# A change to a kernel

A Trainium2 kernel in raw Bass. Each change is traced through the code before it is run; then its result is given, and at the end why.

## The inputs

From the reference program:

~~~python
kernel_name = 'mk_conv_preact_d2_conv_nchw256_r4_9e6244'
_drawn_inputs = setup_inputs
def setup_inputs(seed: int=0):
    np.random.seed(seed)
    _w = jnp.asarray
    def _rec_inputs():
        import jax
        import jax.numpy as jnp
        _gk = jax.random.key(seed)
        x = -0.000125 + 0.9999 * jax.random.normal(jax.random.fold_in(_gk, 1), (2, 64, 64, 64), jnp.float32)
        return x
    x = _rec_inputs()
    def _L0_conv_setup():
        import jax, jax.numpy as jnp
        import numpy as np
        B, N, D = (2, 64, 64)
        key = jax.random.key(seed)
        ks = jax.random.split(key, 9)
        s = 1.0 / np.sqrt(D)
        return {'pair_repr': jax.random.normal(ks[0], (B, N, N, D), dtype=jnp.float32), 'Wa': jax.random.uniform(ks[1], (D, D), jnp.float32, -s, s), 'ba': jax.random.uniform(ks[2], (D,), jnp.float32, -s, s), 'Wb': jax.random.uniform(ks[3], (D, D), jnp.float32, -s, s), 'bb': jax.random.uniform(ks[4], (D,), jnp.float32, -s, s), 'Wg': jax.random.uniform(ks[5], (D, D), jnp.float32, -s, s), 'bg': jax.random.uniform(ks[6], (D,), jnp.float32, -s, s), 'Wo': jax.random.uniform(ks[7], (D, D), jnp.float32, -s, s), 'bo': jax.random.uniform(ks[8], (D,), jnp.float32, -s, s)}
    _L0_conv_all = _L0_conv_setup()
    _L0_conv_in = {k: v for k, v in _L0_conv_all.items() if k in ('Wa', 'ba', 'Wb', 'bb', 'Wg', 'bg', 'Wo', 'bo')}
    del _L0_conv_all
    def _L1_conv_setup():
        import jax, jax.numpy as jnp
        import numpy as np
        from jax import lax
        B, C, H, W = (8, 64, 32, 32)
        KS = 4
        key = jax.random.key(seed)
        x = jax.random.normal(key, (B, C, H, W), dtype=jnp.float32)
        k1 = jnp.array([1.0, 3.0, 3.0, 1.0], dtype=jnp.float32)
        k2 = jnp.outer(k1, k1)
        k2 = k2 / k2.sum() * 4.0
        filt = jnp.broadcast_to(k2[None, None, :, :], (C, 1, KS, KS)).astype(jnp.float32)
        return {'x': x, 'filt': filt}
    _L1_conv_all = _L1_conv_setup()
    _L1_conv_in = {k: v for k, v in _L1_conv_all.items() if k in ('filt',)}
    del _L1_conv_all
    return {'x': x, 'L0_conv_Wa': _L0_conv_in['Wa'], 'L0_conv_ba': _L0_conv_in['ba'], 'L0_conv_Wb': _L0_conv_in['Wb'], 'L0_conv_bb': _L0_conv_in['bb'], 'L0_conv_Wg': _L0_conv_in['Wg'], 'L0_conv_bg': _L0_conv_in['bg'], 'L0_conv_Wo': _L0_conv_in['Wo'], 'L0_conv_bo': _L0_conv_in['bo'], 'L1_conv_filt': _L1_conv_in['filt']}
def setup_inputs(seed=0):
    import zlib
    import numpy as np
    out = dict(_drawn_inputs(seed))
    spreads = {}
    factors = {}
    for name, (base, spread) in spreads.items():
        noise = np.random.default_rng([zlib.crc32(name.encode()), seed]).standard_normal(out[name].shape)
        drawn = base * np.exp(spread * noise) if base else spread * noise
        out[name] = jnp.asarray(drawn.astype(out[name].dtype))
    for name, factor in factors.items():
        out[name] = (out[name] * factor).astype(out[name].dtype)
    return out
~~~

## The kernel

This version passes the check below. Lines that stand in the diff are not repeated here, as marked.

~~~python
import numpy as np
import concourse.bass as bass
from concourse import mybir
from contextlib import ExitStack
WAVES = 4
ROWS = 8
CH = 4
TAPS = 16
def place():
    p = np.arange(128)
    return p // 8 % 2, p // 16, p % 8
# ... lines 12 to 21 stand in the diff
    weights = np.zeros((128, 3, 128), np.float32)
    for n, m in enumerate((Wb, Wg, Wo)):
        weights[:64, n, :64] = m
        weights[64:, n, 64:] = m
    cols = np.tile(np.stack([ba[order], bg], axis=1), (2, 1))
    rows = np.tile(np.concatenate([bb, bo])[None, :], (128, 1))
    t, c, q = place()
    channel = 16 * np.arange(WAVES)[None, :] + (2 * c + t)[:, None]
    taps = filt.reshape(64, TAPS)[channel].reshape(128, WAVES * TAPS)
    return [wa, weights.reshape(128, 384), cols, rows, taps]
def preact_pair_mix_blur(nc, x, params, out):
    fp32 = mybir.dt.float32
    ALU = mybir.AluOpType
    ACT = mybir.ActivationFunctionType
    B, C, H, D = x.shape
    UNITS = 2 * WAVES
    LAST = WAVES - 1
    EPS = 1e-5
    def slab_view(image, w, b):
        return image[b, 16 * w:16 * w + 16, :, :].rearrange("c (q r) d -> (c q) (r d)", r=ROWS)
    ctx = ExitStack()
    with ctx:
        def sb(name, shape):
            return ctx.enter_context(nc.sbuf_tensor(name, shape, fp32))
        def pb(name, shape):
            return ctx.enter_context(nc.psum_tensor(name, shape, fp32))
# ... lines 48 to 55 stand in the diff
        bo = brow[:, D:2 * D].rearrange("p (n d) -> p n d", n=1)
        ftap = ftap.rearrange("p (w a b) -> p w a b", w=WAVES, a=4)
        xs = sb("xs", [128, WAVES, 2, ROWS, D])
        gn = sb("gn", [128, WAVES, ROWS, 2, D])
        xb = sb("xb", [128, WAVES, 2, ROWS, D])
        rt = sb("rt", [128, WAVES, ROWS * 128])
        abd = sb("abd", [128, 2, 2, 2, ROWS * 32])
        bsb = sb("bsb", [128, 2, CH, 128])
        gate = sb("gate", [128, 2, 512])
        zt = sb("zt", [128, WAVES, ROWS * 128])
        x1 = sb("x1", [128, WAVES, 2, ROWS + 1, D + 1])
# ... lines 67 to 84 stand in the diff
        ps_a = pb("ps_a", [128, 2, 512])
        ps_b = pb("ps_b", [128, 512])
        ps_g = pb("ps_g", [128, 512])
        ps_ab = pb("ps_ab", [128, 512])
        ps_o = pb("ps_o", [128, 512])
        ps_s = pb("ps_s", [128, 512])
        masks_in, params_in = sem("masks_in"), sem("params_in")
        xs_in = [[sem(f"xs_in{w}_{b}") for b in range(2)] for w in range(WAVES)]
# ... lines 93 to 99 stand in the diff
        b_done, bsb_ready = sem("b_done"), sem("bsb_ready")
        g_done, gate_ready = sem("g_done"), sem("gate_ready")
        ab_done, zt_ready = sem("ab_done"), sem("zt_ready")
# ... lines 103 to 120 stand in the diff
            return wave.rearrange("p (i r q) -> p i r q", r=ROWS, q=8)[:, :, 4 * n:4 * n + 4, :]
        def by_image(bank):
            return bank[:].rearrange("p (r i q) -> p i r q", r=4, q=8)
        @block.sync
        def _(sp):
            def load(w, b):
                sp.dma_start(xs[:, w, b, :, :].rearrange("p r d -> p (r d)"),
                             slab_view(x, w, b)).then_inc(xs_in[w][b], 16)
            load(0, 0)
            load(0, 1)
            sp.dma_start(par[:, 0:MASKS], params[:, 0:MASKS]).then_inc(masks_in, 16)
            sp.dma_start(par[:, MASKS:], params[:, MASKS:]).then_inc(params_in, 16)
# ... lines 133 to 143 stand in the diff
            own_steps = [0]
            def link(ins):
                own_steps[0] += 1
# ... lines 147 to 202 stand in the diff
            nc.scalar.activation(warm[:], half[:, 0:1], ACT.Sigmoid)
            def transposed_out(w, n):
                act.wait_ge(t_done, 2 * w + n + 1)
                nc.scalar.activation(rows_of(rt[:, w, :], n), by_image(ps_t), ACT.Copy).then_inc(rt_ready, 1)
            def a_out(g):
                act.wait_ge(a_done, g + 1)
                if g >= 2:
                    act.wait_ge(ab_done, g - 1)
                for t in range(2):
                    s = slice(64 * t, 64 * t + 64)
                    last = nc.scalar.activation(abd[s, g % 2, :, t, :], ps_a[s, :, 0:256], ACT.Identity,
                                                bias=bcol[s, 0:1])
                last.then_inc(abd_ready, 1)
            def gate_out(g):
                act.wait_ge(g_done, g + 1)
# ... lines 218 to 232 stand in the diff
                for k in range(2):
                    nc.scalar.activation(prod[:, n % 2, k, :, :], x1[:, w, b, 1:ROWS + 1, k:D + k], ACT.Copy,
                                         scale=coef[:, w, b, k + 2:k + 3]).then_inc(prod_ready, 1)
            transposed_out(0, 0)
            act.wait_ge(params_in, 16)
            act.wait_ge(abd_zeroed, 1)
            for g in range(UNITS):
                w, n = divmod(g, 2)
                a_out(g)
                if n == 1 and w + 1 < WAVES:
# ... lines 243 to 263 stand in the diff
        def _(dve):
            steps = [0]
            def link(ins):
# ... lines 267 to 315 stand in the diff
                if g >= 2:
                    dve.wait_ge(ab_done, g - 1)
                nc.vector.tensor_tensor(
                    bsb[:, g % 2, :, :].rearrange("p c (b l) -> p (c b) l", b=2),
                    ps_b[:].rearrange("p (n l) -> p n l", l=D),
                    bb.broadcast_to([128, 2 * CH, D]), ALU.add).then_inc(bsb_ready, 1)
            def z_out(g):
                w, n = divmod(g, 2)
                dve.wait_ge(gate_ready, g + 1)
                dve.wait_ge(ab_done, g + 1)
                nc.vector.tensor_tensor(images(zt[:, w, :], n), ps_ab[:].rearrange("p (r x) -> p r x", r=ROWS),
                                        gate[:, g % 2, :].rearrange("p (r x) -> p r x", r=ROWS),
                                        ALU.mult).then_inc(zt_ready, 1)
            def x1_out(w, n):
                dve.wait_ge(o_done, 2 * w + n + 1)
# ... lines 331 to 346 stand in the diff
                link(nc.vector.scalar_tensor_tensor(yw, x1[:, LAST, 0, row:ROWS + row, col:D + col],
                                                    taps[:, LAST, k:k + 1], yw, ALU.mult, ALU.add))
            nc.vector.memset(zeros[:], 0.0).then_inc(zeros_set, 1)
            for buf in range(2):
# ... lines 351 to 429 stand in the diff
            def idle_products(n):
# ... lines 431 to 446 stand in the diff
                    pe.wait_ge(gn0_ready, n + 1)
                else:
                    pe.wait_ge(gn_ready, w)
                    pe.wait_ge(rt_ready, 2 * w - 1 + n)
                ps = ps_o if (w, n) == (0, 1) else ps_t
                for r in range(4):
                    last = nc.tensor.transpose(ps[:, 128 * r:128 * r + 128], gn[:, w, 4 * n + r, :, :].rearrange("p b d -> p (b d)"), ident)
                last.then_inc(t_done, 1)
            def product_a(g):
                w, n = divmod(g, 2)
                if g == 0:
                    pe.wait_ge(rt0_dve, 1)
                pe.wait_ge(rt_ready, 2 * w + 1)
                if g >= 1:
                    pe.wait_ge(abd_ready, g)
                cols = rt[:, w, 512 * n:512 * n + 512].rearrange("p (c t j) -> p t c j", c=CH, t=2)
                for b in range(2):
                    for t in range(2):
                        last = nc.tensor.matmul(
                            ps_a[64 * t:64 * t + 64, b, 0:256].rearrange("p (c j) -> p c j", c=CH),
                            W_A[64 * b:64 * b + 64, :], cols[64 * b:64 * b + 64, t, :, :], start=True, stop=True)
                last.then_inc(a_done, 1)
            def product_b(g):
                w, n = divmod(g, 2)
                if g >= 1:
                    pe.wait_ge(bsb_ready, g)
                for c in range(CH):
                    last = nc.tensor.matmul(ps_b[:, 128 * c:128 * c + 128], rt[:, w, 128 * (CH * n + c):128 * (CH * n + c) + 128], W_B,
                                            start=True, stop=True)
                last.then_inc(b_done, 1)
            def product_g(g):
                w, n = divmod(g, 2)
                if g >= 1:
                    pe.wait_ge(gate_ready, g)
                nc.tensor.matmul(ps_g[:].rearrange("p (r i q) -> p r i q", r=ROWS, q=8), W_G,
                                 rt[:, w, 512 * n:512 * n + 512].rearrange("p (i r q) -> p r i q", r=ROWS, q=8),
                                 start=True, stop=True).then_inc(g_done, 1)
            def product_ab(g):
                pe.wait_ge(abd_ready, g + 1)
                pe.wait_ge(bsb_ready, g + 1)
                if g >= 1:
                    pe.wait_ge(zt_ready, g)
                a = abd[:, g % 2, :, :, :].rearrange("p b t (c j) -> p b c t j", c=CH)
                ab = ps_ab[:].rearrange("p (r c t q) -> p c t r q", r=ROWS, t=2, c=CH)
                for c in range(CH):
                    for b in range(2):
                        last = nc.tensor.matmul(ab[64 * b:64 * b + 64, c, :, :, :],
                                                bsb[:, g % 2, c, 64 * b:64 * b + 64],
                                                a[:, b, c, :, :].rearrange("p t (r q) -> p t r q", q=8),
                                                start=True, stop=True)
# ... lines 497 to 574 stand in the diff
    from concourse.bass_utils import run_bass_kernel_spmd as _run
    given = [np.asarray(a) for a in (L0_conv_Wa, L0_conv_ba, L0_conv_Wb, L0_conv_bb, L0_conv_Wg, L0_conv_bg,
                                     L0_conv_Wo, L0_conv_bo, L1_conv_filt)]
    arrays = {
        "x": np.ascontiguousarray(x),
        "params": np.ascontiguousarray(np.concatenate(mask_columns() + parameter_columns(*given), axis=1)),
    }
    nc = _bacc.Bacc("TRN2", target_bir_lowering=False, num_devices=1)
    args = [nc.dram_tensor(n, a.shape, mybir.dt.from_np(a.dtype), kind="ExternalInput").ap()
            for n, a in arrays.items()]
    out = nc.dram_tensor("out", arrays["x"].shape, mybir.dt.float32, kind="ExternalOutput").ap()
    preact_pair_mix_blur(nc, *args, out)
    return _run(nc, [arrays], core_ids=[0]).results[0]["out"]
~~~

## The check

Each version is built for the chip and then run in the instruction-level simulator with its race detector on. The run must end, and the outputs must be finite and agree with the reference within bounds. A version can fail by a data race, a semaphore race, a deadlock, NaN or inf, wrong values, a read of memory that it has not written, or a refusal by the build. The simulator fills memory that was never written with NaN and refuses most reads of bytes that still belong to an earlier tile.

## Change 1, to the kernel above

~~~diff
--- before.py
+++ after.py
@@ -12,10 +12,10 @@
 def mask_columns():
     p = np.arange(128)
     t, c, q = place()
-    minus_average = (c[:, None] == c[None, :]) / -16.0
+    average = (c[:, None] == c[None, :]) / 16.0
     above = (p[:, None] == p[None, :] + 1) & (q[None, :] != 7)
-    minus_last = -np.diag((q == 7).astype(np.float32))
-    return [m.astype(np.float32) for m in (minus_average, np.eye(128), above, minus_last)]
+    minus_last = -(q == 7).astype(np.float32)[:, None]
+    return [m.astype(np.float32) for m in (average, np.eye(128), above, minus_last)]
 def parameter_columns(Wa, ba, Wb, bb, Wg, bg, Wo, bo, filt):
     order = (8 * np.arange(8)[None, :] + np.arange(8)[:, None]).reshape(64)
     wa = np.concatenate([Wa[:, order]] * 2, axis=0)
@@ -48,8 +48,8 @@
         def sem(name):
             return ctx.enter_context(nc.semaphore(name))
         par = sb("par", [128, params.shape[1]])
-        ends = np.cumsum([0, 128, 128, 128, 128, 64, 128, 128, 128, 2, 2 * D, WAVES * TAPS]).tolist()
-        minus_average, ident, above, minus_last, W_A, W_B, W_G, W_O, bcol, brow, ftap = (
+        ends = np.cumsum([0, 128, 128, 128, 1, 64, 128, 128, 128, 2, 2 * D, WAVES * TAPS]).tolist()
+        average, ident, above, minus_last, W_A, W_B, W_G, W_O, bcol, brow, ftap = (
             par[:, a:b] for a, b in zip(ends, ends[1:]))
         MASKS = ends[2]
         bb = brow[:, 0:D].rearrange("p (n d) -> p n d", n=1)
@@ -67,18 +67,21 @@
         x1b = sb("x1b", [128, 2, ROWS, D])
         y = sb("y", [128, WAVES, 2, ROWS, D])
         prod = sb("prod", [128, 2, 2, ROWS, D])
-        part = sb("part", [128, 2 * WAVES, 2, 6])
-        mv = sb("mv", [128, 2 * WAVES, 2, 2])
-        nmu = sb("nmu", [128, 2 * WAVES, 2])
-        second = sb("second", [128, 2 * WAVES, 2])
-        veps = sb("veps", [128, 2 * WAVES, 2])
-        rstd = sb("rstd", [128, 2 * WAVES, 2])
+        part = sb("part", [128, 2, WAVES, 2, 6])
+        mv = sb("mv", [128, 2, WAVES, 2, 2])
+        minus = sb("minus", [128, 2, 2, WAVES, 2])
+        nmu = minus[:, :, 0, :, :]
+        dev = sb("dev", [128, 2, WAVES, 2])
+        square = sb("square", [128, 2, WAVES, 2])
+        veps = sb("veps", [128, 2, WAVES, 2])
+        rstd = sb("rstd", [128, 2, WAVES, 2])
+        mu_last = sb("mu_last", [128, WAVES, 2])
         coef = sb("coef", [128, WAVES, 2, 4])
         beta = sb("beta", [128, WAVES, 2])
         taps = sb("taps", [128, WAVES, 4])
         tsum = sb("tsum", [128, WAVES])
         diag = sb("diag", [128, 4, 128])
-        half = sb("half", [128, 2])
+        half = sb("half", [128, 4])
         warm = sb("warm", [128, 1])
         zeros = sb("zeros", [128, 128])
         ps_t = pb("ps_t", [128, 512])
@@ -93,7 +96,7 @@
         stored = sem("stored")
         half_set, zeros_set, abd_zeroed = sem("half_set"), sem("zeros_set"), sem("abd_zeroed")
         dve_step, pool_step = sem("dve_step"), sem("pool_step")
-        to_stat, stat_done, stat_read = sem("to_stat"), sem("stat_done"), sem("stat_read")
+        to_stat, stat_done, nmu_ready, veps_ready = sem("to_stat"), sem("stat_done"), sem("nmu_ready"), sem("veps_ready")
         rstd_done, gn0_ready, gn_ready, xb_ready = sem("rstd_done"), sem("gn0_ready"), sem("gn_ready"), sem("xb_ready")
         t_done, rt_ready, rt0_dve = sem("t_done"), sem("rt_ready"), sem("rt0_dve")
         a_done, abd_ready = sem("a_done"), sem("abd_ready")
@@ -103,18 +106,26 @@
         o_done, x1_ready = sem("o_done"), sem("x1_ready")
         taps_ready, diag_ready = sem("taps_ready"), sem("diag_ready")
         pad_ready, halo_done, halo_ready = sem("pad_ready"), sem("halo_done"), sem("halo_ready")
+        act_step = sem("act_step")
         coef_ready, base_ready, prod_ready = sem("coef_ready"), sem("base_ready"), sem("prod_ready")
+        right_ready = sem("right_ready")
         add_done, y_dve = sem("add_done"), sem("y_dve")
         last_base, last_sum, beta_ready, last_shift = (
             sem("last_base"), sem("last_sum"), sem("beta_ready"), sem("last_shift"))
         block = ctx.enter_context(nc.Block())
-        STATS = [(0, 0), (0, 1), (1, 0), (1, 1), (2, 0), (2, 1), (4, 0), (4, 1), (3, 0), (3, 1),
-                 (5, 0), (5, 1), (6, 0), (6, 1), (7, 0), (7, 1)]
-        ROOTS = [0, 1, 2, 4, 3, 5, 6, 7]
+        XJOBS = [range(0, 1), range(1, 2), range(2, 4)]
+        X1JOB = len(XJOBS)
         def nth(job, step):
-            return STATS.index((job, step)) + 1
-        def root(job):
-            return ROOTS.index(job) + 1
+            return 2 * job + step + 1
+        def job_of(tile, job):
+            k, ws = (0, XJOBS[job]) if job < X1JOB else (1, range(job - X1JOB, job - X1JOB + 1))
+            cols = tile[:, k, ws.start:ws.stop]
+            return cols.rearrange("p w b -> p (w b)") if len(cols.shape) == 3 else cols.rearrange("p w b s -> p (w b) s")
+        def both_of(job):
+            k, ws = (0, XJOBS[job]) if job < X1JOB else (1, range(job - X1JOB, job - X1JOB + 1))
+            return minus[:, k, :, ws.start:ws.stop, :].rearrange("p s w b -> p s (w b)")
+        def columns(job):
+            return 2 * len(XJOBS[job]) if job < X1JOB else 2
         def images(tile, n):
             return tile.rearrange("p (r x) -> p r x", r=ROWS)[:, :, 64 * n:64 * n + 64]
         def rows_of(wave, n):
@@ -133,11 +144,16 @@
             for w in range(1, WAVES):
                 for b in range(2):
                     load(w, b)
-            for w in range(WAVES):
-                for b in range(2):
-                    sp.wait_ge(y_dve, 2 * w + b + 1)
-                    sp.dma_start(slab_view(out, w, b),
-                                 y[:, w, b, :, :].rearrange("p r d -> p (r d)")).then_inc(stored, 16)
+            def store(w, b):
+                sp.dma_start(slab_view(out, w, b),
+                             y[:, w, b, :, :].rearrange("p r d -> p (r d)")).then_inc(stored, 16)
+            for w in range(LAST):
+                for b in range(2):
+                    sp.wait_ge(add_done, 2 * w + b + 1)
+                    store(w, b)
+            for n, b in enumerate((1, 0)):
+                sp.wait_ge(y_dve, n + 1)
+                store(LAST, b)
             sp.wait_ge(stored, 16 * 2 * WAVES)
         @block.gpsimd
         def _(pool):
@@ -147,56 +163,59 @@
                 ins.then_inc(pool_step, 1)
                 pool.wait_ge(pool_step, own_steps[0])
             def inverse_root(job):
-                pool.wait_ge(stat_read, nth(job, 1))
-                nc.gpsimd.tensor_tensor(rstd[:, job, :], veps[:, job, :], half[:], ALU.pow).then_inc(rstd_done, 1)
-                pool.wait_ge(rstd_done, root(job))
+                pool.wait_ge(veps_ready, job + 1)
+                nc.gpsimd.tensor_tensor(job_of(rstd, job), job_of(veps, job), half[:, 0:columns(job)],
+                                        ALU.pow).then_inc(rstd_done, 1)
             def normalise(w):
                 for b in range(2):
-                    last = nc.gpsimd.tensor_scalar(gn[:, w, :, b, :], xs[:, w, b, :, :], nmu[:, w, b:b + 1],
-                                                   rstd[:, w, b:b + 1], ALU.add, ALU.mult)
+                    last = nc.gpsimd.tensor_scalar(gn[:, w, :, b, :], xs[:, w, b, :, :], nmu[:, 0, w, b:b + 1],
+                                                   rstd[:, 0, w, b:b + 1], ALU.add, ALU.mult)
                 last.then_inc(gn_ready, 1)
             def add_bo(w):
                 for b in range(2):
                     pool.wait_ge(xs_in[w][b], 16)
                     nc.gpsimd.tensor_tensor(xb[:, w, b, :, :], xs[:, w, b, :, :],
                                             bo.broadcast_to([128, ROWS, D]), ALU.add).then_inc(xb_ready, 1)
+            def add_product(w, b, k):
+                n = 2 * w + b
+                pool.wait_ge(prod_ready, 2 * n + k + 1)
+                return nc.gpsimd.tensor_tensor(y[:, w, b, :, :], y[:, w, b, :, :], prod[:, n % 2, k, :, :], ALU.add)
             def add_products(w, b):
-                n = 2 * w + b
-                pool.wait_ge(base_ready, n + 1)
-                for k in range(2):
-                    pool.wait_ge(prod_ready, 2 * n + k + 1)
-                    last = nc.gpsimd.tensor_tensor(y[:, w, b, :, :], y[:, w, b, :, :], prod[:, n % 2, k, :, :], ALU.add)
-                    if k == 0:
-                        link(last)
-                last.then_inc(add_done, 1)
+                pool.wait_ge(right_ready, 2 * w + b + 1)
+                link(add_product(w, b, 0))
+                add_product(w, b, 1).then_inc(add_done, 1)
             nc.gpsimd.memset(half[:], -0.5).then_inc(half_set, 1)
             pool.wait_ge(half_set, 1)
             inverse_root(0)
+            pool.wait_ge(rstd_done, 1)
             pool.wait_ge(params_in, 16)
+            add_bo(0)
             inverse_root(1)
+            pool.wait_ge(rstd_done, 2)
             normalise(1)
-            add_bo(0)
-            inverse_root(2)
-            normalise(2)
             add_bo(1)
             pool.wait_ge(taps_ready, 1)
             for k in range(4):
                 last = nc.gpsimd.tensor_scalar(diag[:, k, :], ident, taps[:, LAST, k:k + 1], 0.0, ALU.mult, ALU.add)
             last.then_inc(diag_ready, 1)
-            inverse_root(4)
+            inverse_root(2)
+            pool.wait_ge(rstd_done, 3)
+            normalise(2)
+            add_bo(2)
+            normalise(3)
+            inverse_root(X1JOB)
+            add_bo(3)
             add_products(0, 0)
-            inverse_root(3)
-            normalise(3)
             add_products(0, 1)
-            add_bo(2)
-            inverse_root(5)
+            inverse_root(X1JOB + 1)
             add_products(1, 0)
-            add_bo(3)
             add_products(1, 1)
-            inverse_root(6)
+            inverse_root(X1JOB + 2)
             add_products(2, 0)
-            add_products(2, 1)
-            inverse_root(7)
+            pool.wait_ge(right_ready, 6)
+            link(add_product(2, 1, 0))
+            inverse_root(X1JOB + 3)
+            add_product(2, 1, 1).then_inc(add_done, 1)
         @block.scalar
         def _(act):
             act.wait_ge(half_set, 1)
@@ -218,15 +237,25 @@
                 if g >= 2:
                     act.wait_ge(zt_ready, g - 1)
                 nc.scalar.activation(gate[:, g % 2, :], ps_g[:], ACT.Sigmoid, bias=bcol[:, 1:2]).then_inc(gate_ready, 1)
-            def halo_out(w):
+            def borders(w):
+                act.wait_ge(nmu_ready, X1JOB + w + 1)
+                nc.scalar.activation(mu_last[:, w, :], nmu[:, 1, w, :], ACT.Copy, scale=minus_last).then_inc(act_step, 1)
+                nc.scalar.activation(x1[:, w, :, :, D],
+                                     nmu[:, 1, w, :].rearrange("p (b r) -> p b r", r=1).broadcast_to([128, 2, ROWS + 1]),
+                                     ACT.Copy, scale=-1.0).then_inc(pad_ready, 1)
+                act.wait_ge(act_step, w + 1)
                 act.wait_ge(halo_done, w + 1)
-                nc.scalar.activation(x1[:, w, :, ROWS, :], ps_o[:, 0:2 * (D + 1)].rearrange("p (b d) -> p b d", b=2),
-                                     ACT.Copy).then_inc(halo_ready, 1)
-            def filter_terms(w, b):
-                n = 2 * w + b
+                below = (ps_b if w == LAST else ps_o)[:, 0:2 * D].rearrange("p (b d) -> p b d", b=2)
+                for b in range(2):
+                    last = nc.scalar.activation(x1[:, w, b, ROWS, 0:D], below[:, b, :], ACT.Identity,
+                                                bias=mu_last[:, w, b:b + 1])
+                last.then_inc(halo_ready, 1)
+            def filter_base(w, b):
                 act.wait_ge(coef_ready, w + 1)
                 nc.scalar.activation(y[:, w, b, :, :], x1[:, w, b, 0:ROWS, 0:D], ACT.Identity,
                                      bias=beta[:, w, b:b + 1], scale=coef[:, w, b, 0:1]).then_inc(base_ready, 1)
+            def filter_products(w, b):
+                n = 2 * w + b
                 if n >= 2:
                     act.wait_ge(add_done, n - 1)
                 act.wait_ge(halo_ready, w + 1)
@@ -243,21 +272,25 @@
                     transposed_out(w + 1, 0)
                     transposed_out(w + 1, 1)
                 if n == 1 and w >= 1:
-                    halo_out(w - 1)
+                    borders(w - 1)
                 gate_out(g)
                 if g >= 3:
-                    filter_terms((g - 3) // 2, (g - 3) % 2)
-            filter_terms(LAST - 1, 1)
+                    filter_base((g - 3) // 2, (g - 3) % 2)
+                if g == UNITS - 1:
+                    filter_base(LAST - 1, 1)
+                if g >= 3:
+                    filter_products((g - 3) // 2, (g - 3) % 2)
+            filter_products(LAST - 1, 1)
             act.wait_ge(x1_ready, 2 * WAVES)
             nc.scalar.activation(y[:, LAST, 0, :, :], x1[:, LAST, 0, 0:ROWS, 0:D], ACT.Copy,
                                  scale=taps[:, LAST, 0:1]).then_inc(last_base, 1)
-            halo_out(LAST)
+            borders(LAST)
             act.wait_ge(halo_ready, WAVES)
             act.wait_ge(add_done, 2 * LAST - 1)
             nc.scalar.activation(prod[:, 0, 0, :, :], x1[:, LAST, 0, 1:ROWS + 1, 0:D], ACT.Copy,
                                  scale=taps[:, LAST, 2:3]).then_inc(last_shift, 1)
             act.wait_ge(beta_ready, 1)
-            for b in range(2):
+            for b in (1, 0):
                 nc.scalar.activation(x1b[:, b, :, :], x1[:, LAST, b, 0:ROWS, 0:D], ACT.Identity,
                                      bias=beta[:, LAST, b:b + 1]).then_inc(last_base, 1)
         @block.vector
@@ -267,49 +300,43 @@
                 steps[0] += 1
                 ins.then_inc(dve_step, 1)
                 dve.wait_ge(dve_step, steps[0])
+            def x_part(w, b):
+                dve.wait_ge(xs_in[w][b], 16)
+                return nc.vector.bn_stats(part[:, 0, w, b, :], xs[:, w, b, :, :].rearrange("p r d -> p (r d)"))
+            def x1_part(w):
+                dve.wait_ge(x1_ready, 2 * w + 2)
+                for b in range(2):
+                    last = nc.vector.bn_stats(part[:, 1, w, b, :], x1[:, w, b, 0:ROWS, 0:D])
+                link(last)
             def aggregate(job):
-                for b in range(2):
-                    last = nc.vector.bn_aggr(mv[:, job, b, :], part[:, job, b, :])
+                for n in range(columns(job)):
+                    last = nc.vector.bn_aggr(job_of(mv, job)[:, n, :], job_of(part, job)[:, n, :])
                 last.then_inc(to_stat, 1)
-            def x_stats(w):
-                for b in range(2):
-                    dve.wait_ge(xs_in[w][b], 16)
-                    last = nc.vector.bn_stats(part[:, w, b, :], xs[:, w, b, :, :].rearrange("p r d -> p (r d)"))
-                link(last)
-                aggregate(w)
-            def x1_stats(w):
-                dve.wait_ge(x1_ready, 2 * w + 2)
-                for b in range(2):
-                    last = nc.vector.bn_stats(part[:, WAVES + w, b, :], x1[:, w, b, 0:ROWS, 0:D])
-                link(last)
-                aggregate(WAVES + w)
             def deviation(job):
+                n = columns(job)
                 dve.wait_ge(stat_done, nth(job, 0))
-                for b in range(2):
-                    last = nc.vector.tensor_scalar(second[:, job, b:b + 1], ps_s[:, b:b + 1], ps_s[:, b:b + 1],
-                                                   mv[:, job, b, 1:2], ALU.mult, ALU.add)
-                last.then_inc(to_stat, 1)
-                nc.vector.tensor_copy(nmu[:, job, :], ps_s[:, 2:4]).then_inc(stat_read, 1)
+                nc.vector.tensor_scalar(both_of(job), ps_s[:, 0:16].rearrange("p (s n) -> p s n", s=2)[:, :, 0:n],
+                                        -1.0, None, ALU.mult).then_inc(nmu_ready, 1)
+                link(nc.vector.tensor_tensor(job_of(dev, job), job_of(mv, job)[:, :, 0], ps_s[:, 0:n], ALU.subtract))
+                nc.vector.tensor_tensor(job_of(square, job), job_of(dev, job), job_of(dev, job),
+                                        ALU.mult).then_inc(to_stat, 1)
             def variance(job):
+                n = columns(job)
                 dve.wait_ge(stat_done, nth(job, 1))
-                nc.vector.tensor_scalar(veps[:, job, :], ps_s[:, 0:2], -1.0, EPS, ALU.mult, ALU.add).then_inc(stat_read, 1)
-            def pad(w):
-                dve.wait_ge(stat_read, nth(WAVES + w, 0))
-                nc.vector.tensor_scalar(x1[:, w, :, 0:ROWS, D],
-                                        nmu[:, WAVES + w, :].rearrange("p (b r) -> p b r", r=1).broadcast_to([128, 2, ROWS]),
-                                        -1.0, None, ALU.mult).then_inc(pad_ready, 1)
+                nc.vector.scalar_tensor_tensor(job_of(veps, job), ps_s[:, 16:16 + n], EPS, both_of(job)[:, 1, :],
+                                               ALU.add, ALU.subtract).then_inc(veps_ready, 1)
             def shift_term(w):
-                nc.vector.scalar_tensor_tensor(beta[:, w, :], nmu[:, WAVES + w, :], tsum[:, w:w + 1],
-                                               rstd[:, WAVES + w, :], ALU.mult, ALU.mult).then_inc(beta_ready, 1)
+                nc.vector.scalar_tensor_tensor(beta[:, w, :], nmu[:, 1, w, :], tsum[:, w:w + 1],
+                                               rstd[:, 1, w, :], ALU.mult, ALU.mult).then_inc(beta_ready, 1)
             def filter_coefs(w):
-                dve.wait_ge(rstd_done, root(WAVES + w))
+                dve.wait_ge(rstd_done, X1JOB + w + 1)
                 nc.vector.tensor_tensor(
                     coef[:, w, :, 1:4],
                     taps[:, w, 1:4].rearrange("p (o k) -> p o k", o=1).broadcast_to([128, 2, 3]),
-                    rstd[:, WAVES + w, :].rearrange("p (b o) -> p b o", o=1).broadcast_to([128, 2, 3]), ALU.mult)
-                nc.vector.tensor_scalar(coef[:, w, :, 0], rstd[:, WAVES + w, :], taps[:, w, 0:1], 1.0, ALU.mult, ALU.add)
-                nc.vector.scalar_tensor_tensor(beta[:, w, :], nmu[:, WAVES + w, :], tsum[:, w:w + 1],
-                                               rstd[:, WAVES + w, :], ALU.mult, ALU.mult).then_inc(coef_ready, 1)
+                    rstd[:, 1, w, :].rearrange("p (b o) -> p b o", o=1).broadcast_to([128, 2, 3]), ALU.mult)
+                nc.vector.tensor_scalar(coef[:, w, :, 0], rstd[:, 1, w, :], taps[:, w, 0:1], 1.0, ALU.mult, ALU.add)
+                nc.vector.scalar_tensor_tensor(beta[:, w, :], nmu[:, 1, w, :], tsum[:, w:w + 1],
+                                               rstd[:, 1, w, :], ALU.mult, ALU.mult).then_inc(coef_ready, 1)
                 dve.wait_ge(coef_ready, w + 1)
             def b_out(g):
                 dve.wait_ge(b_done, g + 1)
@@ -331,16 +358,18 @@
                 if n == 0:
                     dve.wait_ge(xb_ready, 2 * w + 2)
                 rows = slice(4 * n, 4 * n + 4)
+                bank = ps_t if (w, n) == (LAST, 1) else ps_o
                 nc.vector.tensor_tensor(
                     x1[:, w, :, rows, 0:D].rearrange("p b r d -> p r b d"),
-                    ps_o[:].rearrange("p (r b d) -> p r b d", b=2, d=D),
+                    bank[:].rearrange("p (r b d) -> p r b d", b=2, d=D),
                     xb[:, w, :, rows, :].rearrange("p b r d -> p r b d"), ALU.add).then_inc(x1_ready, 1)
             def filter_right(w, b):
                 n = 2 * w + b
-                dve.wait_ge(add_done, n + 1)
+                dve.wait_ge(base_ready, n + 1)
+                dve.wait_ge(pad_ready, w + 1)
                 yw = y[:, w, b, :, :]
                 nc.vector.scalar_tensor_tensor(yw, x1[:, w, b, 0:ROWS, 1:D + 1], coef[:, w, b, 1:2], yw, ALU.mult,
-                                               ALU.add).then_inc(y_dve, 1)
+                                               ALU.add).then_inc(right_ready, 1)
             def last_tap(k):
                 row, col = k // 2, k % 2
                 yw = y[:, LAST, 0, :, :]
@@ -351,79 +380,88 @@
                 nc.vector.memset(abd[0:64, buf, :, 1, :], 0.0)
                 last = nc.vector.memset(abd[64:128, buf, :, 0, :], 0.0)
             last.then_inc(abd_zeroed, 1)
-            x_stats(0)
+            for b in range(2):
+                last = x_part(0, b)
+            link(last)
+            aggregate(0)
             deviation(0)
             variance(0)
-            dve.wait_ge(rstd_done, root(0))
-            dve.wait_ge(stat_read, nth(0, 0))
+            x_part(1, 0)
+            dve.wait_ge(rstd_done, 1)
+            dve.wait_ge(nmu_ready, 1)
             for n in range(2):
                 for b in range(2):
                     last = nc.vector.tensor_scalar(gn[:, 0, 4 * n:4 * n + 4, b, :], xs[:, 0, b, 4 * n:4 * n + 4, :],
-                                                   nmu[:, 0, b:b + 1], rstd[:, 0, b:b + 1], ALU.add, ALU.mult)
+                                                   nmu[:, 0, 0, b:b + 1], rstd[:, 0, 0, b:b + 1], ALU.add, ALU.mult)
                 last.then_inc(gn0_ready, 1)
+            link(x_part(1, 1))
             dve.wait_ge(t_done, 2)
             nc.vector.tensor_copy(rows_of(rt[:, 0, :], 1), by_image(ps_o)).then_inc(rt0_dve, 1)
-            x_stats(1)
+            aggregate(1)
+            x_part(2, 0)
+            deviation(1)
             dve.wait_ge(params_in, 16)
             nc.vector.tensor_copy(taps[:].rearrange("p w (a b) -> p w a b", b=2), ftap[:, :, 1:4:2, 1:4:2])
             nc.vector.tensor_reduce(tsum[:], ftap[:, :, 1:4:2, 1:4:2], mybir.AxisListType.XY, ALU.add).then_inc(taps_ready, 1)
             dve.wait_ge(taps_ready, 1)
             for g in range(UNITS):
                 w, n = divmod(g, 2)
-                if n == 0:
-                    if w >= 1:
-                        x1_out(w - 1, 0)
-                    if w + 1 < WAVES:
-                        deviation(w + 1)
+                if g == 0:
+                    variance(1)
+                    b_out(0)
+                    x_part(2, 1)
+                    x_part(3, 0)
+                    z_out(0)
+                elif g == 1:
+                    link(x_part(3, 1))
+                    b_out(1)
+                    aggregate(2)
+                    z_out(1)
+                elif n == 0:
+                    x1_out(w - 1, 0)
+                    if g == 2:
+                        deviation(2)
                     b_out(g)
-                    if w >= 1:
-                        x1_out(w - 1, 1)
-                    if w + 1 < WAVES:
-                        variance(w + 1)
-                    if w >= 1:
-                        x1_stats(w - 1)
+                    x1_out(w - 1, 1)
+                    if g == 2:
+                        variance(2)
+                    x1_part(w - 1)
+                    aggregate(X1JOB + w - 1)
+                    z_out(g)
                     if g >= 4:
-                        filter_right((g - 4) // 2, 0)
+                        filter_right((g - 4) // 2, 1)
+                else:
+                    deviation(X1JOB + w - 1)
+                    variance(X1JOB + w - 1)
+                    b_out(g)
+                    filter_coefs(w - 1)
                     z_out(g)
-                else:
-                    if w >= 1:
-                        deviation(WAVES + w - 1)
-                        pad(w - 1)
-                    b_out(g)
-                    if w >= 1:
-                        variance(WAVES + w - 1)
-                    if w + 2 < WAVES:
-                        x_stats(w + 2)
-                    if g >= 5:
-                        filter_right((g - 4) // 2, 1)
-                    if w >= 1:
-                        filter_coefs(w - 1)
-                    z_out(g)
+                    filter_right((g - 3) // 2, 0)
+            job = X1JOB + LAST
             x1_out(LAST, 0)
-            filter_right(LAST - 1, 0)
             x1_out(LAST, 1)
-            x1_stats(LAST)
-            deviation(WAVES + LAST)
-            pad(LAST)
+            x1_part(LAST)
+            aggregate(job)
+            filter_right(LAST - 1, 1)
+            deviation(job)
             dve.wait_ge(pad_ready, WAVES)
             dve.wait_ge(last_base, 1)
             last_tap(1)
-            variance(WAVES + LAST)
-            filter_right(LAST - 1, 1)
-            dve.wait_ge(rstd_done, root(WAVES + LAST))
-            shift_term(LAST)
+            variance(job)
             dve.wait_ge(halo_ready, WAVES)
             last_tap(3)
+            dve.wait_ge(rstd_done, job + 1)
+            shift_term(LAST)
+            dve.wait_ge(last_base, 2)
+            dve.wait_ge(last_sum, 1)
+            nc.vector.scalar_tensor_tensor(y[:, LAST, 1, :, :], ps_a[:, 0, :].rearrange("p (r d) -> p r d", d=D),
+                                           rstd[:, 1, LAST, 1:2], x1b[:, 1, :, :], ALU.mult,
+                                           ALU.add).then_inc(y_dve, 1)
             dve.wait_ge(last_shift, 1)
             yw = y[:, LAST, 0, :, :]
             link(nc.vector.tensor_tensor(yw, yw, prod[:, 0, 0, :, :], ALU.add))
-            dve.wait_ge(last_base, 2)
-            nc.vector.scalar_tensor_tensor(yw, yw, rstd[:, WAVES + LAST, 0:1], x1b[:, 0, :, :], ALU.mult,
-                                           ALU.add).then_inc(y_dve, 1)
             dve.wait_ge(last_base, 3)
-            dve.wait_ge(last_sum, 1)
-            nc.vector.scalar_tensor_tensor(y[:, LAST, 1, :, :], ps_a[:, 0, :].rearrange("p (r d) -> p r d", d=D),
-                                           rstd[:, WAVES + LAST, 1:2], x1b[:, 1, :, :], ALU.mult,
+            nc.vector.scalar_tensor_tensor(yw, yw, rstd[:, 1, LAST, 0:1], x1b[:, 0, :, :], ALU.mult,
                                            ALU.add).then_inc(y_dve, 1)
         @block.tensor
         def _(pe):
@@ -431,16 +469,17 @@
                 for _ in range(n):
                     nc.tensor.matmul(ps_g[:, 0:128], zeros[:], zeros[:], start=True, stop=True)
             def stat_product(job, step):
+                n = columns(job)
                 pe.wait_ge(to_stat, nth(job, step))
-                if nth(job, step) > 1:
-                    pe.wait_ge(stat_read, nth(job, step) - 1)
                 if step == 0:
-                    means = mv[:, job, :, 0].rearrange("p (o b) -> p o b", o=1)
-                    nc.tensor.matmul(ps_s[:, 0:4].rearrange("p (o b) -> p o b", o=2), minus_average,
-                                     means.broadcast_to([128, 2, 2]), start=True, stop=False)
-                    nc.tensor.matmul(ps_s[:, 0:2], ident, mv[:, job, :, 0], start=False, stop=True).then_inc(stat_done, 1)
+                    if job >= 1:
+                        pe.wait_ge(veps_ready, job)
+                    nc.tensor.matmul(ps_s[:, 0:16].rearrange("p (s n) -> p s n", s=2)[:, :, 0:n], average,
+                                     job_of(mv, job).rearrange("p n s -> p s n"), start=True,
+                                     stop=True).then_inc(stat_done, 1)
                 else:
-                    nc.tensor.matmul(ps_s[:, 0:2], minus_average, second[:, job, :], start=True,
+                    pe.wait_ge(nmu_ready, job + 1)
+                    nc.tensor.matmul(ps_s[:, 16:16 + n], average, job_of(square, job), start=True,
                                      stop=True).then_inc(stat_done, 1)
             def transposes(w, n):
                 if w == 0:
@@ -497,78 +536,91 @@
                 last.then_inc(ab_done, 1)
             def product_o(w, n):
                 pe.wait_ge(zt_ready, 2 * w + 2)
-                if n == 1:
+                if n == 1 and w < LAST:
                     pe.wait_ge(x1_ready, 2 * w + 1)
-                elif w >= 1:
+                elif n == 0 and w >= 1:
                     pe.wait_ge(halo_ready, w)
+                elif n == 1:
+                    pe.wait_ge(rt_ready, 2 * WAVES - 1)
+                bank = ps_t if (w, n) == (LAST, 1) else ps_o
                 for r in range(4):
-                    last = nc.tensor.matmul(ps_o[:, 128 * r:128 * r + 128],
+                    last = nc.tensor.matmul(bank[:, 128 * r:128 * r + 128],
                                             zt[:, w, 128 * (4 * n + r):128 * (4 * n + r) + 128], W_O,
                                             start=True, stop=True)
                 last.then_inc(o_done, 1)
             def halo(w):
-                pe.wait_ge(x1_ready, 2 * w + 2)
-                pe.wait_ge(pad_ready, w + 1)
-                below = ps_o[:, 0:2 * (D + 1)].rearrange("p (b d) -> p b d", b=2)
-                nc.tensor.matmul(below, above, x1[:, w, :, 0, :], start=True, stop=False)
-                nc.tensor.matmul(below, minus_last,
-                                 nmu[:, WAVES + w, :].rearrange("p (b o) -> p b o", o=1).broadcast_to([128, 2, D + 1]),
-                                 start=False, stop=True).then_inc(halo_done, 1)
-            def last_product(k):
+                pe.wait_ge(x1_ready, 2 * w + (1 if w == LAST else 2))
+                if w == LAST:
+                    pe.wait_ge(bsb_ready, UNITS)
+                below = (ps_b if w == LAST else ps_o)[:, 0:2 * D].rearrange("p (b d) -> p b d", b=2)
+                nc.tensor.matmul(below, above, x1[:, w, :, 0, 0:D], start=True, stop=True).then_inc(halo_done, 1)
+            def last_product(k, rows, cols):
                 row, col = k // 2, k % 2
-                return nc.tensor.matmul(ps_a[:, 0, :].rearrange("p (r d) -> p r d", d=D), diag[:, k, :],
-                                        x1[:, LAST, 1, row:ROWS + row, col:D + col], start=(k == 0), stop=(k == 3))
+                return nc.tensor.matmul(
+                    ps_a[:, 0, :].rearrange("p (r d) -> p r d", d=D)[:, rows, cols], diag[:, k, :],
+                    x1[:, LAST, 1, rows.start + row:rows.stop + row, cols.start + col:cols.stop + col],
+                    start=(k == 0), stop=(k == 2 and rows.stop - rows.start == 1))
             pe.wait_ge(zeros_set, 1)
             idle_products(10)
             pe.wait_ge(masks_in, 16)
             stat_product(0, 0)
             idle_products(2)
             stat_product(0, 1)
-            idle_products(4)
+            idle_products(7)
             transposes(0, 0)
             transposes(0, 1)
+            idle_products(4)
             pe.wait_ge(params_in, 16)
             for g in range(UNITS):
                 w, n = divmod(g, 2)
                 product_a(g)
-                if n == 0:
-                    if w >= 1:
-                        product_o(w - 1, 0)
-                    if w + 1 < WAVES:
-                        stat_product(w + 1, 0)
+                if g == 0:
+                    stat_product(1, 0)
                     product_b(g)
-                    if w >= 1:
-                        product_o(w - 1, 1)
-                    if w + 1 < WAVES:
-                        stat_product(w + 1, 1)
+                    stat_product(1, 1)
                     product_g(g)
                     product_ab(g)
+                elif n == 0:
+                    product_o(w - 1, 0)
+                    if g == 2:
+                        stat_product(2, 0)
+                    product_b(g)
+                    product_o(w - 1, 1)
+                    if g == 2:
+                        stat_product(2, 1)
+                    product_g(g)
+                    product_ab(g)
+                else:
                     if w >= 1:
-                        stat_product(WAVES + w - 1, 0)
-                else:
+                        stat_product(X1JOB + w - 1, 0)
                     if w + 1 < WAVES:
                         transposes(w + 1, 0)
+                    if w >= 1:
+                        stat_product(X1JOB + w - 1, 1)
+                        halo(w - 1)
                     product_b(g)
-                    if w >= 1:
-                        stat_product(WAVES + w - 1, 1)
-                        halo(w - 1)
                     if w + 1 < WAVES:
                         transposes(w + 1, 1)
                     product_g(g)
                     product_ab(g)
+            idle_products(3)
             product_o(LAST, 0)
             product_o(LAST, 1)
+            halo(LAST)
+            every = slice(0, ROWS), slice(0, D)
             pe.wait_ge(diag_ready, 1)
             pe.wait_ge(abd_ready, UNITS)
             pe.wait_ge(x1_ready, 2 * WAVES)
-            last_product(0)
-            stat_product(WAVES + LAST, 0)
-            halo(LAST)
-            last_product(1)
-            stat_product(WAVES + LAST, 1)
+            last_product(0, *every)
+            stat_product(X1JOB + LAST, 0)
+            last_product(1, slice(0, ROWS), slice(0, D - 1))
+            stat_product(X1JOB + LAST, 1)
+            last_product(2, slice(0, ROWS - 1), slice(0, D))
+            pe.wait_ge(pad_ready, WAVES)
+            last_product(1, slice(0, ROWS), slice(D - 1, D))
             pe.wait_ge(halo_ready, WAVES)
-            last_product(2)
-            last_product(3).then_inc(last_sum, 1)
+            last_product(3, *every)
+            last_product(2, slice(ROWS - 1, ROWS), slice(0, D)).then_inc(last_sum, 1)
 def kernel(x, L0_conv_Wa, L0_conv_ba, L0_conv_Wb, L0_conv_bb, L0_conv_Wg, L0_conv_bg, L0_conv_Wo, L0_conv_bo,
            L1_conv_filt):
     import concourse.bacc as _bacc
~~~

### Trace

1. Inventory, in diff order.
 - Masks: `average` is positive, `minus_last` becomes one column, and `ends` has a 1 in its place.
 - Tiles: `part`, `mv`, `minus`/`nmu`, `dev`, `square`, `veps`, `rstd` are indexed by kind and wave. `mu_last` is new and `half` has 4 columns.
 - Semaphores: `nmu_ready` and `veps_ready` replace `stat_read`. `act_step` and `right_ready` are new.
 - Jobs: seven instead of eight, with job 2 covering waves 2 and 3.
 - SP stores wait on `add_done`, and for the last wave on `y_dve`.
 - Pool: new order, and products are added after the right tap.
 - ACT: `borders`, `filter_base`, `filter_products`.
 - DVE: statistics, variance and tail reordered. `x1_out(LAST, 1)` reads `ps_t`.
 - PE: `stat_product` uses `ps_s` 0:16 and 16:16+n, `halo(LAST)` uses `ps_b`, last products are split by range, and there are extra `idle_products` calls, which write `ps_g`.

2. Masks. `MASKS = ends[2]` = 256, so `masks_in` covers `average` and `ident`, while `above` and `minus_last` arrive with `params_in`. `borders` runs on ACT after its `act.wait_ge(params_in, 16)`. The list order in `mask_columns` matches `ends`, so the layout agrees.

3. Statistics shapes. For job 2, `mv[:, 0, 2:4]` is [128,2,2,2], which becomes [128,4,2] and then `p s n` [128,2,4]. The output takes `ps_s` columns 0..3 and 8..11. `both_of` gives [128,2,4]. `half[:, 0:4]` matches `rstd` [128,4]. Algebra: `minus` holds -mean and -mean variance; `veps` = average(dev²) + EPS - (-variance). That is the group variance plus EPS.

4. Statistics counts. `to_stat` rises by aggregate then square in job order 0..6. DVE runs agg0, dev0, agg1, dev1, agg2 (g=1), dev2 and agg3 (g=2), dev3 (g=3), agg4 (g=4), dev4 (g=5), agg5 and dev5 (g=6, 7), then agg6 and dev6. PE follows the same order, so `2 * job + step + 1` holds. Is `ps_s` overwritten while it is read? Step 0 waits `veps_ready` >= job; step 1 waits `to_stat` and `nmu_ready`, and the `dev` operation that reads `ps_s` is linked before `square`. Covered.

5. Unlinked `x_part` calls: each aggregate is preceded by a linked last part (`link(x_part(1, 1))`, `link(x_part(3, 1))`, `link(last)`), and VectorE is a strict FIFO queue. Closed.

6. Pool roots. `rstd_done` reaches 1..7 in job order. `normalise(1)` follows the wait for 2, and `normalise(2)` and `(3)` follow the wait for 3. `gn_ready` 1, 2, 3 serves `transposes` w=1, 2, 3. `filter_coefs(w)` waits X1JOB+w+1 = 4, 5, 6, and the tail waits 7. These match.

7. Possible cycle at g=3? DVE deviation(3) and variance(3) need PE steps 7 and 8. PE `stat_product(3, 0)` needs aggregate 3 (g=2) and `veps_ready` 3. `transposes(2, 0)` needs `gn_ready` 2, which follows Pool root 2. `filter_coefs(0)` needs root 4, which Pool issues after `normalise(3)` and before any products. ACT does `gate_out(3)` before `filter_base(0, 0)`, so `z_out(3)` can finish before `filter_right(0, 0)`. No cycle.

8. Middle and late trips. At g=7 `filter_coefs(2)` needs root 6, behind `add_products(1, 1)`, which needs `right_ready` 4 (DVE g=6) and `prod_ready` 8 (ACT g=6, whose `add_done` 2 is earlier). ACT at g=7 does gate, base(2,0), base(2,1), then products(2,0) with `add_done` 3. Pool gives that before root 6. This too advances.

9. `borders`. The pad column is nmu × -1 = mean, rows 0..8. Bottom row: `above` product plus `mu_last`, which is the mean only where q==7. `act_step` orders `mu_last` before its use as bias. `filter_right` waits `pad_ready` w+1; `filter_products` waits `halo_ready` w+1, later on the same engine. `halo` reads columns 0:D only, apart from the column ACT writes. Closed.

10. Bank reuse. `halo(w)` in `ps_o` follows `x1_ready` 2w+2, and `product_o(w+1, 0)` waits `halo_ready` w+1. `halo(LAST)` in `ps_b` waits `bsb_ready` 8, the last `ps_b` reader. `product_o(LAST, 1)` in `ps_t` waits `rt_ready` 7, and ACT's transposed outputs number exactly 7 (one for wave 0, two for each later wave). All covered.

11. `idle_products(n)` issues `nc.tensor.matmul(ps_g[:, 0:128], zeros[:], zeros[:], ...)` with no wait. The calls before the g loop precede any `product_g`, and PE writes in order, so no reader exists then. The new call `idle_products(3)` stands after the loop and before `product_o(LAST, 0)`. Has ACT finished reading the last `ps_g`? At g=7, `product_g(7)` waits `gate_ready` 7, writes all of `ps_g` and raises `g_done` to 8. ACT's `gate_out(7)` then reads `ps_g[:]` and raises `gate_ready` to 8.

12. What PE waits for between them: `product_ab(7)` waits `abd_ready` 8, `bsb_ready` 8 and `zt_ready` 7. `abd_ready` 8 comes from `a_out(7)`, which ACT issues before `borders(2)` and `gate_out(7)`. `bsb_ready` 8 comes from `b_out(7)`, before `z_out(7)`, the only waiter on `gate_ready` 8. What precedes `b_out(7)` on DVE is deviation and variance of job 5, neither dependent on gate 8. `zt_ready` 7 depends on gate 7 only. The first wait implying gate 8 is `pe.wait_ge(zt_ready, 2 * w + 2)` = 8 in `product_o(LAST, 0)`, after the idle products.

13. So the zero matmuls to `ps_g` columns 0..127 and ACT's read of the same bank and all quadrants are unordered. The Trainium skill's page "PSUM — Partial Sum Buffer" says that different engines on one bank and quadrant at once collide and that hardware does not arbitrate. If the write came first, `gate` would also hold sigmoid(bias) for those columns; the race exists whichever comes first.

14. Tail, briefly. In `ps_a`, last products start only at k=0 over the full range, after `abd_ready` 8; the partial ranges add each tap once. `last_base` 2 is image 1 and 3 is image 0, matching the DVE reads. `y_dve` 1 and 2 match stores (1, 0). `add_done` totals 6 for the six earlier stores. Nothing further.

15. Weighing: waits, counts and shapes elsewhere hold, and no deadlock was found. The single fault is the unguarded `idle_products(3)` against `gate_out(7)`, present on every schedule as a missing order. The race detector should report it before any value comparison.

Verdict before the run: it fails with a data race (chance of passing: 4 in 100).

### Result

The version failed with a data race.

~~~text
PsumBankConflict: PSUM bank conflict (core 0): PE WRITE(ps_g) and the earlier Activation READ(ps_g) both use PSUM bank 4, partitions 0-31, and nothing orders them: the earlier instruction is Activation instruction #56 and engine PE is only synchronized with Activation instructions through #51.
Prior Instruction I-278 : ACT Activation wait:S[zt_ready]>=6 out=[dt.float32@gate_set+512:[[1024, 128], [1, 512]]] in=[dt.float32@ps_g_set:[[512, 128], [1, 512]], dt.float32@par_set+834:[[1027, 128], [1, 1]], 1, 0] func=ActivationFunctionType.Sigmoid  update:S[gate_ready]++1
Current Instruction I-880 :  PE Matmult out=[dt.float32@ps_g_set:[[512, 128], [1, 128]]] in=[dt.float32@zeros_set:[[128, 128], [1, 128]], dt.float32@zeros_set:[[128, 128], [1, 128]]] start_tensor_calc=True stop_tensor_calc=True tile_size=(128, 128) tile_position=(0, 0) 
~~~

## Trying a fix

Steps 11 to 13 found it: I-880 is the first matmul of the post-loop `idle_products(3)`, and Activation instruction #56 (I-278) is the Sigmoid of `gate_out(7)`; PE is synchronized only through #51. The repair tried here orders PE after `gate_ready` 8 before those matmuls.

~~~diff
--- before.py
+++ after.py
@@ -604,4 +604,5 @@
                     product_g(g)
                     product_ab(g)
+            pe.wait_ge(gate_ready, UNITS)
             idle_products(3)
             product_o(LAST, 0)
~~~

`gate_ready` reaches `UNITS` = 8 only when `gate_out(7)` has read `ps_g`, so the zero matmuls follow every reader. ACT needs only `g_done` 8 and `halo_done` 3 from PE there, both issued before the new wait, so no cycle arises. Earlier idle calls precede every `product_g`. No count or space changes. The remaining risk is a fault in the rearranged tail that this first stop hid. Chance of passing: 89 in 100.

The patched version passed the check.

The run confirms that the added wait removes the conflict and that no further fault stops the simulator; the patched version was not run on a chip. It cures the fault and keeps all of the change, giving up only the overlap of the three zero matmuls with `gate_out(7)`. "ACT needs only `g_done` 8 and `halo_done` 3" is too narrow: `a_out(7)` before them also waits `a_done` 8 and `ab_done` 6, likewise issued earlier.

## Why change 1 failed

The deciding rule, that accesses by two engines to one PSUM bank and quadrant must be ordered, comes from the Trainium skill's page "PSUM — Partial Sum Buffer". Such a collision raises an error and mostly gives the reader wrong data, so a chip run could go wrong if the two overlap. Before the change, the idle matmuls all stood ahead of the g loop, and inside it `product_g(g)` waits `gate_ready` g.

The trace in hindsight. Steps 11 and 12 decided it, and both hold. Recounted: `rt_ready` totals 1 + 2 × 3 = 7, and the jobs number 3 + 4 = 7. The passing run of the patched version, which differs only in one wait before the idle matmuls, shows that the statistics counts, the cycles of steps 7 and 8 and the tail of step 14 cause no failure in the simulator.

To carry over. When filler matmuls are inserted or moved, list the accesses by other engines to the bank and quadrants they write, and see that each is ordered before or after them. For an earlier access, such as the last read here, find a wait earlier on the tensor queue that cannot pass until that access has completed, directly or through another engine's semaphore. A wait that is already met by an instruction which the reader's engine issued before the read does not serve.
